# A change to a kernel

A Trainium2 kernel in raw Bass. Each change is traced through the code before it is run; then its result is given, and at the end why.

## The inputs

The reference program's inputs, by name, type and shape:

~~~text
x: float32 [8, 64, 64, 96]
L0_conv_in_proj_w: float32 [384, 96]
L0_conv_conv_w: float32 [192, 1, 3, 3]
L0_conv_conv_b: float32 [192]
L0_conv_x_proj_w: float32 [4, 38, 192]
L0_conv_dt_projs_w: float32 [4, 192, 6]
L0_conv_dt_projs_b: float32 [4, 192]
L0_conv_A_logs: float32 [768, 16]
L0_conv_Ds: float32 [768]
L0_conv_out_norm_w: float32 [192]
L0_conv_out_norm_b: float32 [192]
L0_conv_out_proj_w: float32 [96, 192]
L1_attn_Wqkv: float32 [96, 288]
L1_attn_bqkv: float32 [288]
L1_attn_Wff: float32 [96, 96]
L1_attn_bff: float32 [96]
L1_ffn_W1: float32 [384, 96]
L1_ffn_b1: float32 [384]
L1_ffn_W2: float32 [96, 384]
L1_ffn_b2: float32 [96]
~~~

## The kernel

This version passes the check below. Parts that the changes do not touch are left out, as marked.

~~~python
import concourse.bass as bass
from concourse import mybir
from contextlib import ExitStack
FP32 = mybir.dt.float32
BF16 = mybir.dt.bfloat16
FP16 = mybir.dt.float16
FP8 = mybir.dt.float8e5
ALU = mybir.AluOpType
ACT = mybir.ActivationFunctionType
ds = bass.ds
H = W = 64
L = H * W
C = 96
DI = 192
NSTATE = 16
RANK = 6
NK = 4
HEADS = 6
TILES = 3
SEG = 1024
NSEG = L // SEG
CH = 512
NCH = L // CH
SPLIT = 3
FF = 4 * C
PAD = H + 2
def at(ap, i):
    if isinstance(i, int):
        return ap[:, i]
    rest = "".join(f" d{n}" for n in range(len(ap.shape) - 2))
    if not rest:
        return ap[:, ds(i, 1)]
    names = rest.split()
    return ap[:, ds(i, 1)].rearrange(f"p o{rest} -> p (o {names[0]})" + "".join(" " + n for n in names[1:]))
# ... lines 35 to 42 left out
def phase1(nc, a, scan_in, gn, NP):
    ctx = ExitStack()
    with ctx:
# ... lines 46 to 49 left out
        ident = sb("p1_ident", [128, 128])
# ... lines 51 to 62 left out
        zeros = sb("p1_zeros", [128, SEG])
        pstat = ps("p1_pstat", [C, 2, 2])
        pproj = ps("p1_pproj", [128, 3, CH])
        pconv = ps("p1_pconv", [128, 4, CH])
        w_loaded = sem("p1_w_loaded")
        x_loaded = sem("p1_x_loaded")
# ... lines 69 to 91 left out
        def _(sp):
            for dst, src in ((w_in[:, :, :], a["w_in_x"]), (gmat[:, :], a["gmat"]), (ident[:, :], a["ident"]),
                             (taps[:, :, :], a["taps"]), (cbias[:, :], a["conv_b"])):
                sp.dma_start(dst, src).then_inc(w_loaded, 16)
            sp.sem_inc(stored0, 32)
            sp.sem_inc(stored, 48)
            with sp.Fori(0, NP) as p:
                sp.wait_ge(proj_mm, p * NJ + 1)
                for i in range(2):
                    sp.dma_start(xin[:, i, :], a["xT"][:, ds((p * 2 + i) * L, L)]).then_inc(x_loaded, 16)
                for t in range(TILES):
# ... lines 103 to 106 left out
                    sp.sem_inc(sp_tick, 1)
                    sp.wait_ge(flip_pool, q + 1)
                    for k in range(NK):
                        src = at(order[0][:, :, :], q % 2) if k == 0 else order[k][:, :]
                        dst = scan_in[ds((p * NK + k) * NSEG, NSEG), :, t, :].rearrange("s p j -> p s j")
# ... lines 112 to 120 left out
        def _(pool):
            nc.gpsimd.memset(padded[:, :, :, :], 0.0).then_inc(pad_zeroed, 1)
            nc.gpsimd.memset(zeros[:, :], 0.0).then_inc(pad_zeroed, 1)
            with pool.Fori(0, NP * TILES) as q:
                pool.wait_ge(silu_done, q * NCH + NCH + 4)
                pool.wait_ge(stored, q * 48 + 48)
                pool.sem_inc(pool_tick, 1)
                nc.gpsimd.tensor_copy(order[2][:, ::-1], at(order[0][:, :, :], q % 2)).then_inc(flip_pool, 1)
        @block.vector
        def _(dve):
            nc.vector.memset(eps[:, :], 1e-5).then_inc(diag_made, 1)
            dve.wait_ge(w_loaded, 80)
            for c in range(2):
                for tap in range(9):
                    nc.vector.tensor_scalar(diag[:, c, tap, :], ident[:, :], taps[:, c, tap:tap + 1], None,
                                            ALU.mult).then_inc(diag_made, 1)
            dve.sem_inc(proj_mm, 1)
            with dve.Fori(0, NP) as p:
                dve.wait_ge(x_loaded, p * 32 + 32)
                for i in range(2):
                    for c in range(NCH):
                        last = nc.vector.bn_stats(bst[:, i, c, :], xin[:, i, c * CH:(c + 1) * CH])
                last.then_inc(small, 1)
                dve.wait_ge(small, p * CHAIN + 1)
                dve.sem_inc(dve_tick, 1)
# ... lines 146 to 151 left out
                nc.vector.tensor_tensor(dev[:, :], mv[:, :, 0], gmean[:, :], ALU.subtract).then_inc(small, 1)
                dve.wait_ge(small, p * CHAIN + 4)
                nc.vector.tensor_tensor(dev[:, :], dev[:, :], dev[:, :], ALU.mult).then_inc(gn_done, 1)
                dve.wait_ge(gn_done, p * 3 + 1)
                nc.vector.tensor_tensor(wvar[:, :], dev[:, :], mv[:, :, 1], ALU.add).then_inc(small, 1)
                dve.wait_ge(sd_done, p + 1)
                nc.vector.reciprocal(gn[:, 0, ds(p * 2, 2)], gsd[:, :]).then_inc(gn_done, 1)
                dve.wait_ge(gn_done, p * 3 + 2)
                nc.vector.scalar_tensor_tensor(gn[:, 1, ds(p * 2, 2)], gmean[:, :], -1.0, gn[:, 0, ds(p * 2, 2)],
                                               ALU.mult, ALU.mult).then_inc(gn_done, 1)
                for t in range(TILES):
# ... lines 163 to 165 left out
                    x0 = at(order[0][:, :, :], q % 2).rearrange("p (h w) -> p w h", h=H)
# ... lines 167 to 170 left out
        def _(act):
            act.wait_ge(pad_zeroed, 1)
            act.sem_inc(proj_out, 3)
            act.sem_inc(silu_done, 4)
            with act.Fori(0, NP) as p:
# ... lines 176 to 179 left out
                for i in range(2):
                    nc.scalar.activation(xin[:, i, :], xin[:, i, :], ACT.Identity, bias=gn[:, 1, ds(p * 2 + i, 1)],
                                         scale=gn[:, 0, ds(p * 2 + i, 1)]).then_inc(normed, 1)
# ... lines 183 to 190 left out
                for j in range(NJ):
# ... lines 192 to 195 left out
                    nc.scalar.activation(at(order[0][:, :, :], (p * TILES + t) % 2)[:, c * CH:(c + 1) * CH],
# ... lines 197 to 199 left out
        def _(pe):
            pe.wait_ge(w_loaded, 80)
            pe.wait_ge(diag_made, 19)
            pe.sem_inc(conv_mm, NJ)
            with pe.Fori(0, NP) as p:
                pe.wait_ge(small, p * CHAIN + 2)
                nc.tensor.matmul(pstat[:, 0, :], gmat[:, :], mv[:, :, 0], start=True, stop=True).then_inc(stat_mm, 1)
                pe.wait_ge(small, p * CHAIN + 5)
                nc.tensor.matmul(pstat[:, 1, :], gmat[:, :], wvar[:, :], start=True, stop=True).then_inc(stat_mm, 1)
                pe.wait_ge(normed, p * 2 + 2)
                for j in range(NJ):
                    t, c = divmod(j, NCH)
                    pe.wait_ge(proj_out, p * NJ + j + 1)
                    cols = slice(c * CH, (c + 1) * CH)
                    if t < 2:
                        last = nc.tensor.matmul(pproj[:, j % 3, :], w_in[:, 0, :], xin[:, t, cols], start=True, stop=True)
                    else:
                        nc.tensor.matmul(pproj[:, j % 3, :], w_in[:, 1, :], xin[:, 0, cols], start=True, stop=False)
                        last = nc.tensor.matmul(pproj[:, j % 3, :], w_in[:, 2, :], xin[:, 1, cols], start=False, stop=True)
                    last.then_inc(proj_mm, 1)
                for j in range(NJ):
                    t, c = divmod(j, NCH)
                    if c == 0:
                        pe.wait_ge(proj_out, p * NJ + NCH * (t + 1) + 3)
                    pe.wait_ge(silu_done, p * NJ + j + 1)
                    for tap in range(9):
                        dy, dx = divmod(tap, 3)
                        last = nc.tensor.matmul(pconv[:, j % 4, :], diag[:, t // 2, tap, :],
                                                padded[:, t, 8 * c + dy:8 * c + dy + 8, dx:dx + W],
                                                start=(tap == 0), stop=(tap == 8))
                    last.then_inc(conv_mm, 1)
def phase2(nc, a, scan_in, scan_out, NP):
    NS = NP * NK * NSEG
# ... lines 233 to 240 stand in the diff
        x = sb("x", [128, 2, TILES, SEG])
        dt = sb("dt", [128, 2 * TILES, SEG])
        dtx = sb("dtx", [128, 2 * TILES, SEG])
        partsB = sb("partsB", [SPLIT * 32, 2, SEG], BF16)
        partsC = sb("partsC", [SPLIT * 32, 2, SEG], BF16)
        xdbl = sb("xdbl", [96, SEG])
        hi = sb("hi", [96, SEG], BF16)
        mid = sb("mid", [96, SEG], BF16)
        lo = sb("lo", [96, SEG], BF16)
        rest = sb("rest", [96, SEG])
        tail = sb("tail", [128, SEG])
        relu = sb("relu", [128, SEG])
        dA = sb("dA", [128, RING, SEG])
        h = sb("h", [128, RING, SEG])
        Cb = sb("Cb", [128, RING, SEG])
        prod = sb("prod", [128, RING, SEG])
        ybuf = sb("ybuf", [128, SEG])
        state = sb("state", [128, TILES * NSTATE])
        sel = sb("sel", [96, TILES, NSTATE, 128], BF16)
        ident = sb("ident", [128, 128])
        wx = sb("wx", [128, TILES, 96])
        wdt = sb("wdt", [2 * RANK, 128])
        bdt = sb("bdt", [128, NK * TILES])
        Aneg = sb("Aneg", [128, NK * TILES * NSTATE])
        bc = ps("bc", [128, 2, SEG])
        shared = ps("shared", [128, SEG])
        ysum = ps("ysum", [128, SEG])
        c_loaded = sem("c_loaded")
        a_ready = sem("a_ready")
        x_loaded = sem("x_loaded")
        wx_loaded = sem("wx_loaded")
        wdt_loaded = sem("wdt_loaded")
        parts_loaded = sem("parts_loaded")
        bc_ready = sem("bc_ready")
        shared_full = sem("shared_full")
        shared_free = sem("shared_free")
        hi_done = sem("hi_done")
        split_done = sem("split_done")
        sp_self = sem("sp_self")
        sp_done = sem("sp_done")
        dt_done = sem("dt_done")
        dtx_done = sem("dtx_done")
        exp_done = sem("exp_done")
        u_done = sem("u_done")
        scan_done = sem("scan_done")
        st_done = sem("st_done")
        st_zero = sem("st_zero")
        dve_tick = sem("dve_tick")
        p_done = sem("p_done")
        y_done = sem("y_done")
        y_evac = sem("y_evac")
        y_stored = sem("y_stored")
        block = ctx.enter_context(nc.Block())
        @block.sync
        def _(sp):
            for dst, src in ((sel[:, :, :, :], a["sel"]), (ident[:, :], a["ident"]), (bdt[:, :], a["dt_b"]),
                             (Aneg[:, :], a["A_logs"])):
                sp.dma_start(dst, src).then_inc(c_loaded, 16)
            def load_x(s, slot):
                sp.dma_start(at(x[:, :, :, :], slot), scan_in[ds(s, 1), :, :, :].rearrange("o p t j -> p (o t) j")
                             ).then_inc(x_loaded, 16)
            def order_of(s):
                return (s // NSEG) % NK
            def load_wx(s):
                sp.dma_start(wx[:, :, :], a["wx"][ds(order_of(s), 1), :, :, :].rearrange("o p t m -> p (o t) m")
                             ).then_inc(wx_loaded, 16)
            def load_wdt(q):
                sp.dma_start(wdt[:, :], a["wdt"][ds(order_of(q // TILES) * TILES + q % TILES, 1), :, :]
                             .rearrange("o p m -> (o p) m")).then_inc(wdt_loaded, 16)
            def stack_parts(slot):
                for part, src in enumerate((hi, mid, lo)):
                    for dst, row in ((partsB, 32), (partsC, 64)):
                        sp.dma_start(at(dst[32 * part:32 * part + 32, :, :], slot), src[row:row + 32, :]
                                     ).then_inc(parts_loaded, 16)
# ... lines 315 to 321 stand in the diff
            load_wx(1)
            sp.wait_ge(split_done, 3)
            stack_parts(0)
            for q in range(TILES):
                sp.wait_ge(shared_full, 2 + q)
                load_wdt(q + 1)
            sp.wait_ge(parts_loaded, 96)
            sp.wait_ge(split_done, 6)
            stack_parts(1)
            with sp.Fori(0, NS) as s:
                sp.wait_ge(dtx_done, s * TILES + TILES)
                sp.wait_ge(shared_full, s * STEP_USES + FIRST_USES)
                sp.wait_ge(x_loaded, s * 16 + 32)
                load_x(s + 2, s % 2)
# ... lines 336 to 344 stand in the diff
                stack_parts(s % 2)
            sp.wait_ge(x_loaded, 16 * (NS + 2))
# ... lines 347 to 357 stand in the diff
                        last = nc.tensor.matmul(shared[0:96, cols], wx[:, t, :], rhs,
                                                start=(t == 0), stop=(t == TILES - 1))
                last.then_inc(shared_full, 1)
            def spread_dt():
                for half in range(2):
                    cols = slice(half * CH, half * CH + CH)
                    last = nc.tensor.matmul(shared[:, cols], wdt[:, :], xdbl[0:2 * RANK, cols], start=True, stop=True)
                last.then_inc(shared_full, 1)
            def broadcast(parts, out, q, n):
                kind, slot = q % TILES, (q // TILES) % 2
                for half in range(2):
                    cols = slice(half * CH, half * CH + CH)
# ... lines 370 to 380 stand in the diff
                spread_dt()
            pe.wait_ge(wx_loaded, 32)
            pe.wait_ge(x_loaded, 32)
            pe.wait_ge(shared_free, 1 + TILES)
            project(1)
            pe.wait_ge(parts_loaded, 96)
            for n in range(LEAD):
# ... lines 388 to 443 stand in the diff
                                     ACT.Exp, scale=Aneg[:, ds(col, 1)]).then_inc(exp_done, 1)
            def take_c(n):
                nc.scalar.activation(Cb[:, n % RING, :], shared[:, :], ACT.Copy).then_inc(shared_free, 1)
            act.wait_ge(shared_full, 1)
            take_projection()
            act.wait_ge(shared_free, 1)
            nc.scalar.activation(hi[:, :], xdbl[:, :], ACT.Copy).then_inc(hi_done, 1)
            for q in range(TILES):
                act.wait_ge(shared_full, 2 + q)
# ... lines 453 to 458 stand in the diff
            act.wait_ge(shared_free, 2 + TILES)
            act.wait_ge(parts_loaded, 96)
            nc.scalar.activation(hi[:, :], xdbl[:, :], ACT.Copy).then_inc(hi_done, 1)
            act.wait_ge(dt_done, 1)
            for n in range(LEAD):
# ... lines 464 to 503 stand in the diff
                dve.wait_ge(st_zero, order + 1)
                dve.sem_inc(dve_tick, 1)
                with dve.Fori(0, NSEG) as seg:
                    with dve.Fori(0, TILES) as t:
                        q = (order * NSEG + seg) * TILES + t
                        dve.wait_ge(dtx_done, q + 1)
                        for n in range(NSTATE):
                            dve.wait_ge(bc_ready, q * NSTATE + (n + 1))
                            nc.vector.tensor_tensor(bc[:, n % 2, :], bc[:, n % 2, :],
                                                    at(dtx[:, :, :], q % (2 * TILES)),
                                                    ALU.mult).then_inc(u_done, 1)
                            dve.wait_ge(exp_done, q * NSTATE + (n + 1))
                            dve.wait_ge(p_done, q * NSTATE + (n - 3 + HP))
                            dve.wait_ge(st_done, q * (NSTATE // 2) + (n // 2 - 1 + HS))
                            dve.wait_ge(u_done, q * NSTATE + (n + 1))
                            nc.vector.tensor_tensor_scan(h[:, n % RING, :], dA[:, n % RING, :], bc[:, n % 2, :],
                                                         state[:, ds(t * NSTATE + n, 1)],
                                                         ALU.mult, ALU.add).then_inc(scan_done, 1)
            dve.wait_ge(p_done, NS * TILES * NSTATE + HP)
            dve.wait_ge(st_done, NS * TILES * NSTATE // 2 + HS)
            dve.sem_inc(scan_done, 1)
# ... lines 525 to 566 stand in the diff
        sb, ps, sem = memory(nc, ctx)
        y = [sb(f"p3_y{k}", [128, L]) for k in range(NK)]
        xc = sb("p3_xc", [128, L])
        acc = sb("p3_acc", [128, TILES, L])
        x = sb("p3_x", [C, 2, L])
        Ds = sb("p3_Ds", [128, TILES, NK])
        Dsum = sb("p3_Dsum", [128, TILES])
        w_z = sb("p3_w_z", [C, 3, 128])
        wo = sb("p3_wo", [128, TILES, C])
        norm = sb("p3_norm", [128, 2, TILES])
        meanw = sb("p3_meanw", [128, TILES, 2])
        spread = sb("p3_spread", [2, TILES, 128])
        eps = sb("p3_eps", [2, 1])
        mrow = sb("p3_mrow", [2, CH])
        sdrow = sb("p3_sdrow", [2, CH])
        rrow = sb("p3_rrow", [2, CH])
        d = sb("p3_d", [128, TILES, CH])
        sq = sb("p3_sq", [128, TILES, CH])
        gate = sb("p3_gate", [128, TILES, CH])
        xn = sb("p3_xn", [C, 2, CH])
        xo = sb("p3_xo", [C, 2, CH])
        pwide = ps("p3_pwide", [128, TILES, CH])
        pz = ps("p3_pz", [128, 2, CH])
        pout = ps("p3_pout", [C, 2, CH])
        prow = ps("p3_prow", [2, CH])
        w_loaded = sem("p3_w_loaded")
        y_loaded = sem("p3_y_loaded")
        x_loaded = sem("p3_x_loaded")
# ... lines 595 to 616 left out
        cols = lambda c: ds(c * CH, CH)
        @block.sync
        def _(sp):
# ... lines 620 to 622 left out
            sp.sem_inc(stored, 16)
            with sp.Fori(0, NP) as p:
                sp.wait_ge(xo_done, p * NCH + 1)
                for i in range(2):
                    sp.dma_start(x[:, i, :], a["xT"][:, ds((p * 2 + i) * L, L)]).then_inc(x_loaded, 16)
                for t in range(TILES):
                    sp.wait_ge(acc_step, (p * TILES + t) * 3 + 1)
                    for dst, src in ((xc, (scan_in, 0)), (y[0], (scan_out, 0)), (y[3], (scan_out, 3)),
                                     (y[1], (scan_out, 1)), (y[2], (scan_out, 2))):
                        from_ = src[0][ds((p * NK + src[1]) * NSEG, NSEG), :, t, :].rearrange("s p j -> p s j")
                        sp.dma_start(dst[:, :].rearrange("p (s j) -> p s j", s=NSEG), from_).then_inc(y_loaded, 16)
                with sp.Fori(0, NCH) as c:
                    sp.wait_ge(xo_done, p * NCH + c + 2)
                    for i in range(2):
                        sp.dma_start(x1T[:, ds((p * 2 + i) * L + c * CH, CH)], xo[:, i, :]).then_inc(stored, 16)
            sp.wait_ge(stored, 32 * NP * NCH + 16)
        @block.gpsimd
        def _(pool):
            with pool.Fori(0, NP) as p:
                with pool.Fori(0, TILES) as t:
                    q = p * TILES + t
                    pool.wait_ge(y_loaded, q * 80 + 80)
                    nc.gpsimd.tensor_tensor(y[1][:, :], y[1][:, :], y[3][:, ::-1], ALU.add).then_inc(pair_sum, 1)
                with pool.Fori(0, NCH) as c:
# ... lines 647 to 649 left out
                    nc.gpsimd.tensor_tensor(gate[:, :, :], gate[:, :, :], sq[:, :, :], ALU.mult).then_inc(g_done, 1)
        @block.vector
        def _(dve):
            nc.vector.memset(eps[:, :], 1e-5).then_inc(setup, 1)
            dve.wait_ge(w_loaded, 96)
            nc.vector.tensor_reduce(Dsum[:, :], Ds[:, :, :], mybir.AxisListType.X, ALU.add).then_inc(setup, 1)
            dve.wait_ge(setup, 2)
            dve.sem_inc(xo_done, 1)
            dve.sem_inc(acc_step, 1)
            with dve.Fori(0, NP) as p:
                with dve.Fori(0, TILES) as t:
                    q = p * TILES + t
                    dve.wait_ge(y_loaded, q * 80 + 80)
                    s = at(acc[:, :, :], t)
                    nc.vector.scalar_tensor_tensor(s, xc[:, :], Dsum[:, ds(t, 1)], y[0][:, :], ALU.mult, ALU.add
                                                   ).then_inc(acc_step, 1)
                    dve.wait_ge(acc_step, q * 3 + 2)
                    nc.vector.tensor_tensor(s, s, y[2][:, ::-1], ALU.add).then_inc(acc_step, 1)
                    dve.wait_ge(acc_step, q * 3 + 3)
                    dve.wait_ge(pair_sum, q + 1)
                    nc.vector.tensor_tensor(s.rearrange("p (h w) -> p h w", h=H), s.rearrange("p (h w) -> p h w", h=H),
                                            y[1][:, :].rearrange("p (w h) -> p h w", w=W), ALU.add).then_inc(acc_step, 1)
                with dve.Fori(0, NCH) as c:
# ... lines 673 to 675 left out
                    nc.vector.tensor_tensor(d[:, :, :], acc[:, :, cols(c)], pwide[:, :, :], ALU.subtract).then_inc(d_done, 1)
# ... lines 677 to 680 left out
                    nc.vector.tensor_tensor(d[:, :, :], d[:, :, :], pwide[:, :, :], ALU.mult).then_inc(dn_done, 1)
                    dve.wait_ge(out_mm, g + 1)
                    dve.wait_ge(x_loaded, p * 32 + 32)
                    dve.wait_ge(stored, g * 32 + 16)
                    nc.vector.tensor_tensor(xo[:, :, :], x[:, :, cols(c)], pout[:, :, :], ALU.add).then_inc(xo_done, 1)
        @block.scalar
        def _(act):
            act.wait_ge(setup, 1)
            with act.Fori(0, NP) as p:
                act.wait_ge(x_loaded, p * 32 + 32)
                with act.Fori(0, NCH) as c:
                    g = p * NCH + c
                    for i in range(2):
                        nc.scalar.activation(xn[:, i, :], x[:, i, cols(c)], ACT.Identity, bias=gn[:, 1, ds(p * 2 + i, 1)],
                                             scale=gn[:, 0, ds(p * 2 + i, 1)]).then_inc(xn_done, 1)
                    act.wait_ge(row_mm, g * 2 + 1)
                    nc.scalar.activation(mrow[:, :], prow[:, :], ACT.Copy).then_inc(mrow_done, 1)
# ... lines 698 to 709 left out
        def _(pe):
            pe.wait_ge(w_loaded, 96)
            with pe.Fori(0, NP) as p:
                pe.wait_ge(acc_step, p * 9 + 10)
                pe.sem_inc(pe_tick, 1)
                with pe.Fori(0, NCH) as c:
                    g = p * NCH + c
                    for t in range(TILES):
                        last = nc.tensor.matmul(prow[:, :], meanw[:, t, :], acc[:, t, cols(c)], start=(t == 0), stop=(t == 2))
# ... lines 719 to 743 left out
def phase4(nc, a, x1T, gram, rstd, NG):
    PERI = NCH
    ctx = ExitStack()
    with ctx:
        sb, ps, sem = memory(nc, ctx)
        ident = sb("p4_ident", [128, 128])
        eps = sb("p4_eps", [128, 1])
        xt = sb("p4_xt", [C, 2, CH])
# ... lines 752 to 755 left out
        ptok = ps("p4_ptok", [128, 2, CH])
        pgram = ps("p4_pgram", [C + 1, CH])
        w_loaded = sem("p4_w_loaded")
        setup = sem("p4_setup")
        x_loaded = sem("p4_x_loaded")
# ... lines 761 to 769 left out
        def _(sp):
            sp.dma_start(ident[:, :], a["ident"]).then_inc(w_loaded, 16)
            sp.sem_inc(x_loaded, 16)
            with sp.Fori(0, NG) as g:
                sp.wait_ge(tok_mm, g + 1)
                sp.wait_ge(x_loaded, g * 16 + 16)
                sp.dma_start(at(xt[:, :, :], g % 2), x1T[:, ds(g * CH, CH)]).then_inc(x_loaded, 16)
            sp.wait_ge(x_loaded, 16 * (NG + 1))
        @block.vector
        def _(dve):
            nc.vector.memset(eps[:, :], 1e-5).then_inc(setup, 1)
            nc.vector.memset(xh[:, :, :, C:C + 1], 1.0).then_inc(setup, 1)
            dve.sem_inc(xh_done, 2)
            with dve.Fori(0, NG) as g:
                dve.wait_ge(tok_mm, g + 3)
                tok = at(ptok[:, :, 0:4 * C], g % 2).rearrange("p (j c) -> p j c", j=4)
# ... lines 786 to 789 left out
                dve.sem_inc(dve_tick, 1)
# ... lines 791 to 794 left out
                nc.vector.reciprocal(at(rstd[:, :, :], g), sd[:, :]).then_inc(chain, 1)
                dve.wait_ge(chain, g * 3 + 3)
                dve.wait_ge(gram_mm, g + 1)
                for j in range(4):
                    last = nc.vector.tensor_scalar(at(xh[:, :, j, 0:C], g % 2), tok[:, j, :], mv[:, j, 0:1],
                                                   rstd[:, ds(g, 1), j], ALU.subtract, ALU.mult)
                last.then_inc(xh_done, 1)
        @block.scalar
        def _(act):
            act.wait_ge(setup, 1)
            act.sem_inc(gram_out, 1)
            with act.Fori(0, NG // PERI) as b:
                with act.Fori(0, PERI) as c:
# ... lines 808 to 811 left out
                nc.scalar.activation(at(gram[:, :, :], b), pgram[:, 0:C + 1], ACT.Copy).then_inc(gram_out, 1)
        @block.tensor
        def _(pe):
            pe.wait_ge(w_loaded, 16)
            pe.wait_ge(setup, 2)
            pe.sem_inc(tok_mm, 2)
            pe.sem_inc(gram_mm, 2)
            def transpose(c):
                for j in range(4):
                    last = nc.tensor.transpose(ptok[:, c % 2, j * C:(j + 1) * C], xt[:, c % 2, j::4], ident[0:C, 0:C])
# ... lines 822 to 828 left out
            with pe.Fori(0, NG // PERI) as b:
                pe.wait_ge(gram_out, b + 1)
                for c in range(PERI):
                    g = b * PERI + c
                    pe.wait_ge(x_loaded, g * 16 + 32)
# ... lines 834 to 840 left out
def phase5(nc, a, gram, att, NB):
    ctx = ExitStack()
    with ctx:
        sb, ps, sem = memory(nc, ctx)
        ident = sb("p5_ident", [128, 128])
# ... lines 846 to 854 left out
        pw = ps("p5_pw", [C + 1, CH])
# ... lines 856 to 863 left out
        def _(sp):
            for dst, src in ((ident[:, :], a["ident"]), (wq[:, :], a["wq"]), (wk[:, :], a["wk"]), (wv[:, :], a["wv"]),
# ... lines 866 to 870 left out
        def _(dve):
# ... lines 872 to 874 left out
            for b in range(NB):
                last = nc.vector.tensor_copy(att[0:C, b, 0:C], ident[0:C, 0:C])
            last.then_inc(setup, 1)
            with dve.Fori(0, NB) as b:
                dve.wait_ge(setup, b + 2)
                nc.vector.tensor_copy(one[:, :], at(gram[:, :, :], b)).then_inc(taken, 1)
# ... lines 881 to 883 left out
                nc.vector.tensor_tensor(work[0:C, 1, :], heads[:, :], pw[0:C, 0:C], ALU.mult).then_inc(out, 1)
# ... lines 885 to 889 left out
                nc.vector.tensor_tensor(at(att[C:C + 1, :, 0:C], b), work[C:C + 1, 3, :], bff[C:C + 1, :], ALU.add
                                        ).then_inc(row_out, 1)
                dve.wait_ge(mm, b * 5 + 5)
                nc.vector.tensor_copy(at(att[0:C, :, C:2 * C], b), pw[0:C, 0:C]).then_inc(out, 1)
                dve.sem_inc(setup, 1)
        @block.tensor
        def _(pe):
            pe.wait_ge(w_loaded, 128)
            with pe.Fori(0, NB) as b:
# ... lines 899 to 909 left out
def phase6(nc, a, x1T, rstd, att, out, NG):
    ctx = ExitStack()
    with ctx:
        sb, ps, sem = memory(nc, ctx)
        ident = sb("p6_ident", [128, 128])
# ... lines 915 to 925 left out
        xt = sb("p6_xt", [C + 1, 2, CH])
# ... lines 927 to 933 left out
        xq = sb("p6_xq", [C, CH], FP8)
        y16 = sb("p6_y16", [128, 3, CH], FP16)
        h16 = sb("p6_h16", [128, 3, CH], FP16)
        hq = sb("p6_hq", [128, 2, 3, CH], FP8)
# ... lines 938 to 940 left out
        patt = ps("p6_patt", [128, 2, CH])
        pxt = ps("p6_pxt", [C, CH])
        phid = ps("p6_phid", [128, 3, CH])
        pout = ps("p6_pout", [128, CH])
        w_loaded = sem("p6_w_loaded")
        setup = sem("p6_setup")
        x_loaded = sem("p6_x_loaded")
# ... lines 948 to 959 left out
        y_done = sem("p6_y_done")
# ... lines 961 to 970 left out
        def _(sp):
            for dst, src in ((ident[:, :], a["ident"]), (w1[:, :], a["w1"]), (w2[:, :, :], a["w2"]), (b1[:, :], a["b1"]),
                             (b2[:, :], a["b2"].to_broadcast([128, C]))):
                sp.dma_start(dst, src).then_inc(w_loaded, 16)
            def load(g, slot):
                sp.dma_start(xt[0:C, slot, :], x1T[:, ds(g * CH, CH)]).then_inc(x_loaded, 16)
            sp.wait_ge(setup, 1)
            sp.sem_inc(stored, 32)
            load(0, 0)
            sp.wait_ge(x_loaded, 16)
            load(1, 1)
            with sp.Fori(0, NG // 2) as i:
                for u in range(2):
                    g = i * 2 + u
                    sp.wait_ge(att_mm, g + 1)
                    sp.wait_ge(x_loaded, g * 16 + 32)
# ... lines 987 to 989 left out
                    sp.dma_start(tokens[ds(g, 1), :, :, :].rearrange("o p j c -> (o p) j c"), res[:, u, :, :]
                                 ).then_inc(stored, 16)
            sp.wait_ge(x_loaded, 16 * (NG + 2))
            sp.wait_ge(stored, 16 * (NG + 2))
        @block.gpsimd
        def _(pool):
            pool.wait_ge(setup, 10)
            pool.sem_inc(ob_done, 1)
            pool.sem_inc(res_done, 1)
            with pool.Fori(0, NG // 2) as i:
                for u in range(2):
# ... lines 1001 to 1003 left out
                    nc.gpsimd.tensor_tensor(ob16[:, :, :], o16[:, :, :], b2q[:, :, :], ALU.add).then_inc(ob_done, 1)
                    pool.wait_ge(stored, g * 16 + 16)
                    pool.wait_ge(ob_done, g + 2)
                    nc.gpsimd.tensor_tensor(res[:, u, :, :], ob16[:, :, :], at(t2[:, :, :, :], g % 4), ALU.add
                                            ).then_inc(res_done, 1)
        @block.vector
        def _(dve):
            nc.vector.memset(xt[C:C + 1, :, :], 1.0).then_inc(setup, 1)
# ... lines 1012 to 1019 left out
            def residual(g, u):
                dve.wait_ge(xb_done, g + 1)
                for j in range(4):
                    right = patt[:, j // 2, (j % 2) * 2 * C + C:(j % 2) * 2 * C + 2 * C]
                    last = nc.vector.scalar_tensor_tensor(at(t2[:, :, j, :], g % 4), right, rstd[:, ds(g % NG, 1), j],
                                                          x1b[:, j, :], ALU.mult, ALU.add)
                last.then_inc(t_done, 1)
                dve.wait_ge(t_done, g + 1)
                dve.sem_inc(dve_tick, 1)
                for j in range(4):
                    last = nc.vector.bn_stats(bst[:, j, :], at(t2[:, :, j, :], g % 4))
                last.then_inc(chain, 1)
                dve.wait_ge(chain, g * 3 + 1)
                dve.sem_inc(dve_tick, 1)
# ... lines 1034 to 1036 left out
            def normalise(g, u):
# ... lines 1038 to 1042 left out
                for j in range(4):
                    last = nc.vector.tensor_scalar(xh[:, u, j, :], at(t2[:, :, j, :], g % 4), mv[:, j, 0:1], rs[:, j:j + 1],
                                                   ALU.subtract, ALU.mult)
                last.then_inc(xh_done, 1)
            def hidden(g, u):
                dve.wait_ge(y_done, g + 1)
                for m in range(3):
                    last = nc.vector.tensor_scalar(h16[:, m, :], y16[:, m, :], b1q[:, m:m + 1], 0.0, ALU.add, ALU.max)
# ... lines 1051 to 1054 left out
                dve.sem_inc(dve_tick, 1)
# ... lines 1056 to 1061 left out
            with dve.Fori(0, NG // 2) as i:
# ... lines 1063 to 1068 left out
        def _(act):
            act.wait_ge(setup, 10)
            def split_att(g):
# ... lines 1072 to 1075 left out
                nc.scalar.activation(x1b[:, :, :].rearrange("p (k j) c -> p k j c", k=2), left, ACT.Copy).then_inc(xb_done, 1)
# ... lines 1077 to 1079 left out
            def quantise(g):
# ... lines 1081 to 1083 left out
                act.sem_inc(act_tick, 1)
                nc.scalar.activation(xq[:, :], pxt[:, :], ACT.Copy, saturate=False).then_inc(xq_done, 1)
            def hidden(g):
# ... lines 1087 to 1089 left out
                nc.scalar.activation(y16[:, :, :], phid[:, :, :], ACT.Copy).then_inc(y_done, 1)
# ... lines 1091 to 1097 left out
            with act.Fori(0, NG // 2) as i:
                for u in range(2):
# ... lines 1100 to 1103 left out
                    nc.scalar.activation(o16[:, :, :], pout[:, 0:4 * C].rearrange("p (j c) -> p j c", c=C), ACT.Copy
# ... lines 1105 to 1109 left out
        def _(pe):
            pe.wait_ge(setup, 10)
            pe.wait_ge(w_loaded, 80)
            def attend(g, u):
                pe.wait_ge(x_loaded, g * 16 + 16)
                if not (isinstance(g, int) and g < 1):
                    pe.wait_ge(t_done, g)
                for j in range(4):
                    last = nc.tensor.matmul(patt[:, j // 2, (j % 2) * 2 * C:(j % 2 + 1) * 2 * C], xt[:, u, j::4],
                                            at(att[:, :, :], (g % NG) // NCH), start=True, stop=True)
                last.then_inc(att_mm, 1)
            def transpose(g, u):
# ... lines 1122 to 1124 left out
                for j in range(4):
                    last = nc.tensor.transpose(pxt[:, j * 128:(j + 1) * 128], xh[:, u, j, :], ident[:, :])
                last.then_inc(tr_mm, 1)
            def hidden(g):
                pe.wait_ge(xq_done, g + 1)
                if not (isinstance(g, int) and g < 1):
                    pe.wait_ge(y_done, g)
                pe.sem_inc(pe_tick, 1)
# ... lines 1133 to 1139 left out
            pe.sem_inc(o_done, 1)
            with pe.Fori(0, NG // 2) as i:
                for u in range(2):
# ... lines 1143 to 1146 left out
                    pe.sem_inc(pe_tick, 1)
# ... lines 1148 to 1154 left out
def build(nc, a, out):
    B = out.shape[0]
    NP = B // 2
    NS = NP * NK * NSEG
# ... lines 1159 to 1174 left out
def kernel(**inputs):
# ... lines 1176 to 1182 left out
    def halves(w):
# ... lines 1184 to 1248 left out
~~~

## The check

Each version is built for the chip and then run in the instruction-level simulator with its race detector on. The run must end, and the outputs must be finite and agree with the reference within bounds. A version can fail by a data race, a semaphore race, a deadlock, NaN or inf, wrong values, a read of memory that it has not written, or a refusal by the build. The simulator fills memory that was never written with NaN and refuses most reads of bytes that still belong to an earlier tile.

## Change 1, to the kernel above

~~~diff
--- before.py
+++ after.py
@@ -233,8 +233,15 @@
     LEAD = 3
     RING = 4
     FIRST_USES = 2 + TILES + LEAD
-    STEP_USES = TILES * (NSTATE + 1) + 1
-    HP, HY, HE, HS = 4, 4, 1, 2
+    Z_AT = 2
+    PROJECT_AT = (4, 6)
+    DT_AT = 7
+    SPLIT_AT = (11, 13, 15)
+    STEP_USES = TILES * (NSTATE + 1) + len(PROJECT_AT)
+    HN, HP, HY, HS = 1, 4, 4, 2
+    def uses_before(s, t, n, kind, last):
+        extra = sum(1 for at_ in PROJECT_AT if at_ < n) if last else 0
+        return s * STEP_USES + t * (NSTATE + 1) + (FIRST_USES + n + (n > Z_AT) + extra + (kind != "C"))
     ctx = ExitStack()
     with ctx:
         sb, ps, sem = memory(nc, ctx)
@@ -315,7 +322,7 @@
             load_x(0, 0)
             load_wx(0)
             load_wdt(0)
-            sp.sem_inc(y_stored, 16)
+            sp.sem_inc(y_stored, 32)
             sp.wait_ge(x_loaded, 16)
             load_x(1, 1)
             sp.wait_ge(shared_full, 1)
@@ -336,9 +343,9 @@
                 load_wx(s + 2)
                 with sp.Fori(0, TILES) as t:
                     q = s * TILES + t
-                    sp.wait_ge(shared_full, s * STEP_USES + t * (NSTATE + 1) + (FIRST_USES + 4))
+                    sp.wait_ge(shared_full, uses_before(s, t, Z_AT, "z", False) + 1)
                     load_wdt(q + 4)
-                    sp.wait_ge(y_evac, q + 1 + HE)
+                    sp.wait_ge(y_evac, q + 2)
                     sp.dma_start(scan_out[ds(s, 1), :, ds(t, 1), :].rearrange("o p t j -> (o p) (t j)"), ybuf[:, :]
                                  ).then_inc(y_stored, 16)
                 sp.wait_ge(split_done, s * 3 + 9)
@@ -347,11 +354,11 @@
             sp.wait_ge(wx_loaded, 16 * (NS + 2))
             sp.wait_ge(wdt_loaded, 16 * (NS * TILES + 4))
             sp.wait_ge(parts_loaded, 96 * (NS + 2))
-            sp.wait_ge(y_stored, 16 * (NS * TILES + 1))
+            sp.wait_ge(y_stored, 16 * (NS * TILES + 2))
         @block.tensor
         def _(pe):
-            def project(slot):
-                for half in range(2):
+            def project(slot, halves=(0, 1)):
+                for half in halves:
                     cols = slice(half * CH, half * CH + CH)
                     for t in range(TILES):
                         rhs = at(x[:, :, t, :], slot)[:, cols]
@@ -370,11 +377,15 @@
                     last = nc.tensor.matmul(out[:, cols], at(sel[:, :, n, :], kind), at(parts[:, :, cols], slot),
                                             start=True, stop=True)
                 return last
-            pe.sem_inc(y_done, HY)
+            pe.sem_inc(y_done, HY - 1)
             pe.wait_ge(c_loaded, 64)
             pe.wait_ge(wx_loaded, 16)
             pe.wait_ge(x_loaded, 16)
             project(0)
+            for half in range(2):
+                last = nc.tensor.matmul(ysum[:, half * CH:half * CH + CH], ident[:, :],
+                                        x[:, 0, 0, half * CH:half * CH + CH], start=True, stop=True)
+            last.then_inc(y_done, 1)
             for t in range(TILES):
                 pe.wait_ge(wdt_loaded, 16 + 16 * t)
                 pe.wait_ge(shared_free, 1 + t)
@@ -388,56 +399,65 @@
                 pe.wait_ge(shared_free, 2 + TILES + n)
                 broadcast(partsC, shared, 0, n).then_inc(shared_full, 1)
                 if n >= 2:
-                    pe.wait_ge(scan_done, n - 1)
+                    pe.wait_ge(scan_done, n - 1 + HN)
                 broadcast(partsB, bc[:, n % 2, :], 0, n).then_inc(bc_ready, 1)
+            def tile(s, t, last):
+                q = s * TILES + t
+                for n in range(NSTATE):
+                    ahead = n + LEAD
+                    qa, na = (q, ahead) if ahead < NSTATE else (q + 1, ahead - NSTATE)
+                    if ahead == NSTATE:
+                        pe.wait_ge(parts_loaded, s * 96 + 192)
+                    pe.wait_ge(shared_free, uses_before(s, t, n, "C", last))
+                    broadcast(partsC, shared, qa, na).then_inc(shared_full, 1)
+                    pe.wait_ge(scan_done, q * NSTATE + (n + 2 + HN))
+                    broadcast(partsB, bc[:, na % 2, :], qa, na).then_inc(bc_ready, 1)
+                    if n == Z_AT:
+                        pe.wait_ge(wdt_loaded, q * 16 + 64)
+                        pe.wait_ge(shared_free, uses_before(s, t, n, "z", last))
+                        spread_dt()
+                    if last and n in PROJECT_AT:
+                        pe.wait_ge(wx_loaded, s * 16 + 48)
+                        pe.wait_ge(x_loaded, s * 16 + 48)
+                        pe.wait_ge(shared_free, uses_before(s, t, n, "projection", last))
+                        project(s % 2, (PROJECT_AT.index(n),))
+                    pe.wait_ge(p_done, q * NSTATE + (n + 1 + HP))
+                    if n == 0:
+                        pe.wait_ge(y_evac, q + 1)
+                    for half in range(2):
+                        cols = slice(half * CH, half * CH + CH)
+                        y_mm = nc.tensor.matmul(ysum[:, cols], ident[:, :], prod[:, n % RING, cols],
+                                                start=(n == 0), stop=(n == NSTATE - 1))
+                    y_mm.then_inc(y_done, 1)
             with pe.Fori(0, NS) as s:
-                with pe.Fori(0, TILES) as t:
-                    q = s * TILES + t
-                    use = s * STEP_USES + t * (NSTATE + 1) + FIRST_USES
-                    for n in range(NSTATE):
-                        ahead = n + LEAD
-                        qa, na = (q, ahead) if ahead < NSTATE else (q + 1, ahead - NSTATE)
-                        if ahead == NSTATE:
-                            pe.wait_ge(parts_loaded, s * 96 + 192)
-                        pe.wait_ge(shared_free, use + (n + (n > 2)))
-                        broadcast(partsC, shared, qa, na).then_inc(shared_full, 1)
-                        pe.wait_ge(scan_done, q * NSTATE + (n + 2))
-                        broadcast(partsB, bc[:, na % 2, :], qa, na).then_inc(bc_ready, 1)
-                        if n == 2:
-                            pe.wait_ge(wdt_loaded, q * 16 + 64)
-                            pe.wait_ge(shared_free, use + 3)
-                            spread_dt()
-                        pe.wait_ge(p_done, q * NSTATE + (n + 1 + HP))
-                        if n == 0:
-                            pe.wait_ge(y_evac, q + HE)
-                        for half in range(2):
-                            cols = slice(half * CH, half * CH + CH)
-                            last = nc.tensor.matmul(ysum[:, cols], ident[:, :], prod[:, n % RING, cols],
-                                                    start=(n == 0), stop=(n == NSTATE - 1))
-                        last.then_inc(y_done, 1)
-                pe.wait_ge(wx_loaded, s * 16 + 48)
-                pe.wait_ge(x_loaded, s * 16 + 48)
-                pe.wait_ge(shared_free, s * STEP_USES + (FIRST_USES + STEP_USES - 1))
-                project(s % 2)
+                with pe.Fori(0, TILES - 1) as t:
+                    tile(s, t, False)
+                tile(s, TILES - 1, True)
         @block.scalar
         def _(act):
+            nc.scalar.preload_act_table_set("natural_log_exp_and_others")
             act.wait_ge(c_loaded, 64)
             nc.scalar.activation(Aneg[:, :], Aneg[:, :], ACT.Exp).then_inc(a_ready, 1)
             act.wait_ge(a_ready, 1)
             nc.scalar.activation(Aneg[:, :], Aneg[:, :], ACT.Copy, scale=-1.0).then_inc(a_ready, 1)
             act.wait_ge(a_ready, 2)
-            act.sem_inc(y_evac, HE)
             act.sem_inc(st_done, HS)
-            def take_projection():
-                nc.scalar.activation(xdbl[:, :], shared[0:96, :], ACT.Copy).then_inc(shared_free, 1)
+            def take_projection(cols=slice(0, SEG)):
+                nc.scalar.activation(xdbl[:, cols], shared[0:96, cols], ACT.Copy).then_inc(shared_free, 1)
             def take_z(q):
                 col = ((q // (NSEG * TILES)) % NK) * TILES + q % TILES
                 nc.scalar.activation(tail[:, :], shared[:, :], ACT.Abs, bias=bdt[:, ds(col, 1)]).then_inc(sp_self, 1)
                 nc.scalar.activation(relu[:, :], shared[:, :], ACT.Relu, bias=bdt[:, ds(col, 1)]).then_inc(shared_free, 1)
+            def tail_exp(q):
                 act.wait_ge(sp_self, q * 2 + 1)
                 nc.scalar.activation(tail[:, :], tail[:, :], ACT.Exp, scale=-1.0).then_inc(sp_self, 1)
+            def tail_ln(q):
                 act.wait_ge(sp_self, q * 2 + 2)
                 nc.scalar.activation(tail[:, :], tail[:, :], ACT.Ln, bias=1.0).then_inc(sp_done, 1)
+            def take_y(q):
+                act.wait_ge(y_done, q * NSTATE + HY)
+                act.wait_ge(y_stored, q * 16 + 16)
+                nc.scalar.activation(ybuf[:, :], ysum[:, :], ACT.Copy).then_inc(y_evac, 1)
             def decay(q, n):
                 col = ((q // (NSEG * TILES)) % NK) * (TILES * NSTATE) + (q % TILES) * NSTATE + n
                 nc.scalar.activation(dA[:, n % RING, :], at(dt[:, :, :], q % (2 * TILES)),
@@ -453,6 +473,8 @@
                 if q:
                     act.wait_ge(dt_done, q)
                 take_z(q)
+                tail_exp(q)
+                tail_ln(q)
             act.wait_ge(shared_full, 2 + TILES)
             act.wait_ge(split_done, 3)
             take_projection()
@@ -464,40 +486,51 @@
                 decay(0, n)
                 act.wait_ge(shared_full, 3 + TILES + n)
                 take_c(n)
+            def tile(s, t, last):
+                q = s * TILES + t
+                for n in range(NSTATE):
+                    ahead = n + LEAD
+                    qa, na = (q, ahead) if ahead < NSTATE else (q + 1, ahead - NSTATE)
+                    if ahead == NSTATE:
+                        act.wait_ge(dt_done, q + 2)
+                    act.wait_ge(scan_done, q * NSTATE + (n + HN))
+                    decay(qa, na)
+                    if n == 1:
+                        take_y(q)
+                    act.wait_ge(shared_full, uses_before(s, t, n, "C", last) + 1)
+                    act.wait_ge(p_done, q * NSTATE + (n + HP))
+                    take_c(na)
+                    if n % 2:
+                        act.wait_ge(scan_done, q * NSTATE + (n + 1 + HN))
+                        nc.scalar.activation(
+                            state[:, ds(t * NSTATE + (n - 1), 2)],
+                            h[:, (n - 1) % RING:(n - 1) % RING + 2, SEG - 1:SEG].rearrange("p n o -> p (n o)"),
+                            ACT.Copy).then_inc(st_done, 1)
+                    if n == Z_AT:
+                        act.wait_ge(shared_full, uses_before(s, t, n, "z", last) + 1)
+                        act.wait_ge(dt_done, q + TILES)
+                        take_z(q + TILES)
+                    if n == Z_AT + 2:
+                        tail_exp(q + TILES)
+                    if n == Z_AT + 3:
+                        tail_ln(q + TILES)
+                    if last and n in PROJECT_AT:
+                        half = PROJECT_AT.index(n)
+                        act.wait_ge(shared_full, uses_before(s, t, n, "projection", last) + 1)
+                        act.wait_ge(split_done, s * 3 + 6)
+                        take_projection(slice(half * CH, half * CH + CH))
+                    if last and n == PROJECT_AT[1] + 1:
+                        act.wait_ge(shared_free, uses_before(s, t, n, "C", last))
+                        act.wait_ge(parts_loaded, s * 96 + 192)
+                        nc.scalar.activation(hi[:, :], xdbl[:, :], ACT.Copy).then_inc(hi_done, 1)
             with act.Fori(0, NS) as s:
-                with act.Fori(0, TILES) as t:
-                    q = s * TILES + t
-                    use = s * STEP_USES + t * (NSTATE + 1) + FIRST_USES
-                    for n in range(NSTATE):
-                        ahead = n + LEAD
-                        qa, na = (q, ahead) if ahead < NSTATE else (q + 1, ahead - NSTATE)
-                        act.wait_ge(scan_done, q * NSTATE + (n + 1))
-                        if n % 2:
-                            nc.scalar.activation(
-                                state[:, ds(t * NSTATE + (n - 1), 2)],
-                                h[:, (n - 1) % RING:(n - 1) % RING + 2, SEG - 1:SEG].rearrange("p n o -> p (n o)"),
-                                ACT.Copy).then_inc(st_done, 1)
-                        if ahead == NSTATE:
-                            act.wait_ge(dt_done, q + 2)
-                        decay(qa, na)
-                        act.wait_ge(shared_full, use + (n + (n > 2) + 1))
-                        act.wait_ge(p_done, q * NSTATE + (n + HP))
-                        take_c(na)
-                        if n == 2:
-                            act.wait_ge(shared_full, use + 4)
-                            act.wait_ge(dt_done, q + TILES)
-                            take_z(q + TILES)
-                    act.wait_ge(y_done, q * NSTATE + (NSTATE + HY))
-                    act.wait_ge(y_stored, q * 16 + 16)
-                    nc.scalar.activation(ybuf[:, :], ysum[:, :], ACT.Copy).then_inc(y_evac, 1)
-                act.wait_ge(shared_full, s * STEP_USES + (FIRST_USES + STEP_USES))
-                act.wait_ge(split_done, s * 3 + 6)
-                take_projection()
-                act.wait_ge(shared_free, s * STEP_USES + (FIRST_USES + STEP_USES))
-                act.wait_ge(parts_loaded, s * 96 + 192)
-                nc.scalar.activation(hi[:, :], xdbl[:, :], ACT.Copy).then_inc(hi_done, 1)
+                with act.Fori(0, TILES - 1) as t:
+                    tile(s, t, False)
+                tile(s, TILES - 1, True)
+            take_y(NS * TILES)
         @block.vector
         def _(dve):
+            dve.sem_inc(scan_done, HN)
             with dve.Fori(0, NP * NK) as order:
                 dve.wait_ge(st_done, order * (NSEG * TILES * NSTATE // 2) + HS)
                 nc.vector.memset(state[:, :], 0.0).then_inc(st_zero, 1)
@@ -525,42 +558,55 @@
         @block.gpsimd
         def _(pool):
             pool.sem_inc(p_done, HP)
-            def split(step):
-                nc.gpsimd.tensor_tensor(mid[:, :], xdbl[:, :], hi[:, :], ALU.subtract).then_inc(split_done, 1)
-                nc.gpsimd.tensor_tensor(rest[:, :], xdbl[:, :], hi[:, :], ALU.subtract).then_inc(split_done, 1)
-                pool.wait_ge(split_done, step * 3 + 2)
-                nc.gpsimd.tensor_tensor(lo[:, :], rest[:, :], mid[:, :], ALU.subtract).then_inc(split_done, 1)
-            def make_dt(q, xs, xt):
-                slot = q % (2 * TILES)
-                nc.gpsimd.tensor_tensor(at(dt[:, :, :], slot), tail[:, :], relu[:, :], ALU.add).then_inc(dt_done, 1)
+            def split(step, parts=3):
+                if parts in (0, 3):
+                    nc.gpsimd.tensor_tensor(mid[:, :], xdbl[:, :], hi[:, :], ALU.subtract).then_inc(split_done, 1)
+                if parts in (1, 3):
+                    nc.gpsimd.tensor_tensor(rest[:, :], xdbl[:, :], hi[:, :], ALU.subtract).then_inc(split_done, 1)
+                if parts in (2, 3):
+                    pool.wait_ge(split_done, step * 3 + 2)
+                    nc.gpsimd.tensor_tensor(lo[:, :], rest[:, :], mid[:, :], ALU.subtract).then_inc(split_done, 1)
+            def make_dt(q):
+                nc.gpsimd.tensor_tensor(at(dt[:, :, :], q % (2 * TILES)), tail[:, :], relu[:, :], ALU.add
+                                        ).then_inc(dt_done, 1)
+            def make_dtx(q, xs, xt):
                 pool.wait_ge(dt_done, q + 1)
-                nc.gpsimd.tensor_tensor(at(dtx[:, :, :], slot), at(dt[:, :, :], slot),
+                nc.gpsimd.tensor_tensor(at(dtx[:, :, :], q % (2 * TILES)), at(dt[:, :, :], q % (2 * TILES)),
                                         at(x[:, :, :, :].rearrange("p s t j -> p (s t) j"), xs * TILES + xt),
                                         ALU.mult).then_inc(dtx_done, 1)
             pool.wait_ge(hi_done, 1)
             split(0)
             for q in range(TILES):
                 pool.wait_ge(sp_done, q + 1)
-                make_dt(q, 0, q)
+                make_dt(q)
+                make_dtx(q, 0, q)
             pool.wait_ge(parts_loaded, 96)
             pool.wait_ge(hi_done, 2)
             split(1)
+            def tile(s, t, last):
+                q = s * TILES + t
+                for n in range(NSTATE):
+                    pool.wait_ge(exp_done, q * NSTATE + (n + 2))
+                    pool.wait_ge(y_done, q * NSTATE + (n - 3 + HY))
+                    pool.wait_ge(scan_done, q * NSTATE + (n + 1 + HN))
+                    nc.gpsimd.tensor_tensor(prod[:, n % RING, :], h[:, n % RING, :], Cb[:, n % RING, :],
+                                            ALU.mult).then_inc(p_done, 1)
+                    if n == DT_AT:
+                        pool.wait_ge(sp_done, q + (TILES + 1))
+                        make_dt(q + TILES)
+                    if n == DT_AT + 2:
+                        pool.wait_ge(x_loaded, s * 16 + 32)
+                        make_dtx(q + TILES, (s + 1) % 2, t)
+                    if last and n in SPLIT_AT:
+                        part = SPLIT_AT.index(n)
+                        if part == 0:
+                            pool.wait_ge(parts_loaded, s * 96 + 192)
+                            pool.wait_ge(hi_done, s + 3)
+                        split(s + 2, part)
             with pool.Fori(0, NS) as s:
-                with pool.Fori(0, TILES) as t:
-                    q = s * TILES + t
-                    for n in range(NSTATE):
-                        pool.wait_ge(exp_done, q * NSTATE + (n + 2))
-                        pool.wait_ge(y_done, q * NSTATE + (n - 3 + HY))
-                        pool.wait_ge(scan_done, q * NSTATE + (n + 1))
-                        nc.gpsimd.tensor_tensor(prod[:, n % RING, :], h[:, n % RING, :], Cb[:, n % RING, :],
-                                                ALU.mult).then_inc(p_done, 1)
-                        if n == 6:
-                            pool.wait_ge(x_loaded, s * 16 + 32)
-                            pool.wait_ge(sp_done, q + (TILES + 1))
-                            make_dt(q + TILES, (s + 1) % 2, t)
-                pool.wait_ge(parts_loaded, s * 96 + 192)
-                pool.wait_ge(hi_done, s + 3)
-                split(s + 2)
+                with pool.Fori(0, TILES - 1) as t:
+                    tile(s, t, False)
+                tile(s, TILES - 1, True)
 def phase3(nc, a, scan_in, scan_out, x1T, gn, NP):
     ctx = ExitStack()
     with ctx:
~~~

### Trace

1. The hunks in order.
- Constants: `Z_AT`, `PROJECT_AT`, `DT_AT`, `SPLIT_AT`; `STEP_USES` goes from 52 to 53; `HN` is new, `HE` goes; `uses_before` numbers the uses of `shared`.
- SP: `y_stored` starts at 32; waits on `shared_full` and `y_evac` are rewritten; the final `y_stored` count rises by 16.
- PE: `project` takes halves; a dummy matmul writes `ysum` from `x` slot 0; `tile` projects at n=4 and n=6 of the last tile; `scan_done` waits gain `HN`.
- ACT: an activation table preload; split softplus; `take_y` moves to n=1 of the next tile; the state copy follows `take_c`; half projections; `hi` at n=7; a final `take_y`.
- DVE: `dve.sem_inc(scan_done, HN)`.
- Pool: `make_dt` at n=7, `make_dtx` at n=9, `split` at n=11, 13, 15.

2. Does `uses_before` match PE's real order? The prologue uses `shared` for project, three `spread_dt`, project and three C: 8 = `FIRST_USES`. At s=0, t=0 the C uses at n=0, 1, 2 have 8, 9, 10 before them, z has 8+2+1=11, and C at n=3 has 12. In the last tile (base 34+8=42), C at n=4 has 47, projection 48, C at n=5 49, C at n=6 50, projection 51, C at n=7 52. C at n=15 has 42+15+1+2=60, so the step ends at 61=8+53. SP passes `False`, but no `PROJECT_AT` entry is below 2, so its value 12+17t is right. The count agrees throughout.

3. `scan_done` base. After scan k the value is k+2. `decay` of ahead n+3 writes dA slot (n-1)%4 and waits for n+1, so scan n-1 is complete. PE writes `bc` slot (n+3)%2 after n+3, so scan n+1 is complete. The prologue at n=2 waits for 2, so scan 0 is complete. Pool waits for n+2, so scan n is complete. The last PE wait, total+2, is met by the closing `dve.sem_inc(scan_done, 1)`.

4. Who writes `ysum` before `take_y(0)` reads it? PE starts `y_done` at 3, and the dummy matmuls cover both 512-column halves, the second adding 1. `act.wait_ge(y_done, q * NSTATE + HY)` is 4 at q=0, so it follows them. The operands are `ident` (`c_loaded` 64) and x slot 0 (`x_loaded` 16). Can `load_x(2, 0)` overwrite x under the dummy? It waits for `shared_full` 8, incremented by later PE matmuls, and the Trainium skill's TensorE page says MATMULs complete in program order. Closed.

5. `ybuf` and `y_evac`. `take_y(0)` makes `y_evac` 1, and its data is never stored. PE's first ysum write of tile q waits for q+1, after `take_y(q)`. SP stores tile q after q+2, which is `take_y(q+1)`, and that one waited for all 16 y matmuls of tile q. `take_y(q)` waits for `y_stored` 16q+16; with the base 32 this is q-1 stores, tiles 0 to q-2. At q=1 it is 32, no store needed. At the end, `take_y(NS*TILES)` supplies SP's last y_evac and the total is 16*(NS*TILES+2). Closed.

6. Deadlock through `take_y`? PE at q=0, n=0 issues C (`shared_full` 9) and B, then waits for `y_evac` 1. ACT at n=0 needs only that 9; at n=1 it needs scan 0, whose inputs come from the prologue, then takes y. For q>0, the last y matmul of q-1 is behind PE's wait for scan (q,0). That scan needs `exp_done` from ACT n=13 of q-1, `bc_ready` from PE n=13 and copies already made in q-1. Up to and including `take_y`, ACT's n=1 needs nothing that PE issues after the y_evac wait. It closes.

7. The later state copy. Scan m needs the copy of pair m//2-2: scans 4 and 5 need the n=1 copy, scan 6 the n=3 copy. The n=3 copy follows `take_z` at n=2, whose matmul is behind PE's wait for scan 3; scan 3 needs decay 3 (ACT n=0), B 3 (PE n=0) and only the previous tile's copies. At an order boundary the DVE memset waits for the n=15 copy. ACT gets there after C at n=15, which PE issues before its wait for the next tile's scan 0; PE's n=14 wait needs only scan 15. No cycle.

8. Half projections. PE reads x slot s%2 after `x_loaded` 16s+48 and wx after 16s+48; SP issues both loads at the start of step s. SP ends step s-1 after `take_y(3s)`, at n=1 of step s's first tile, well before n=4 of the last tile. Is `xdbl` still read? `spread_dt` at n=2 precedes the projection on PE, and `split_done` 3s+6 covers Pool's reads for step s+1. At n=7, ACT waits for `shared_free` 52 (s=0), which is the second half's increment. `hi` waits for `parts_loaded` 96s+192, so the previous stack has read it.

9. Splits. At n=11 Pool waits for `parts_loaded` 96s+192 and `hi_done` s+3; ACT's step s copy makes s+3. `lo` waits for 3(s+2)+2, and SP for 3s+9. Can `stack_parts(s%2)` overwrite parts while PE still broadcasts step s? PE's last read is at n=12 of the last tile; SP is held additionally by `y_evac` 3s+4, which follows the n=15 y matmul. Closed. The next readers wait at n=13 of step s+1's tiles.

10. Softplus. `take_z(q+3)` waits for `dt_done` q+3, so tail and relu have been read. Exp waits for `sp_self` 2(q+3)+1, Ln for +2, and Pool at n=7 waits for `sp_done` q+4, reached at ACT n=5. ACT does not need p7 before n=8. `make_dtx` waits for dt and x of step s+1; SP reloads that slot only after `dtx_done` 3(s+1)+3. The dt slot (q+3)%6 was last used by tile q-3.

11. Does `exp_done` n+2 still imply C n is in `Cb`? ACT issues `take_c` for n before `decay` for n+1, including across `take_y`; the PSUM page states that ScalarE's queue is strict FIFO. Cb slot (n+3)%4 is rewritten after `p_done` n+4, so p n-1 is complete. The y matmul n reads prod after n+5, and Pool reuses a slot after y n-4.

12. Operands and names. `take_y` reads PSUM and writes SBUF on ACT, and Pool touches only SBUF. `t` is the int 2 in the last tile, and the slot indices stay expressions of s or plain ints. `preload_act_table_set("natural_log_exp_and_others")` names a set that the Trainium skill's ScalarE page lists as holding exp and ln, with relu, copy and abs in every set. Whether the builder accepts the call is not visible in the printed lines. No tensor grows.

13. No fault was found. The riskiest new access is the early `take_y(0)` read of `ysum`, closed by the dummy's `last.then_inc(y_done, 1)` with `HY - 1`. Next is the parts overwrite, closed by `sp.wait_ge(y_evac, q + 2)`. The remaining doubt is the preload call. The forecast is that the version passes.

Verdict before the run: it passes the check (chance of passing: 86 in 100).

### Result

The version passed the check.

## Why change 1 passed

A near version deadlocked:

~~~text
DeadlockException: Deadlock detected!
simulate(): machine quiescent with 15 timeline(s) still parked — deadlock:
  Core 0: ACT waits for SP, SP waits for ACT.
  The program has branches, so an instruction said to be still to come may never run.
  Core 0: ACT is stuck at I-2337 (Activation, kernel.py:460): y_stored (Sem145) is 16 and must be >= 32. SP I-1387 (DMACopy, kernel.py:349) would add 16, but comes 1 instruction after I-5411, where SP is stuck.
[cut]
~~~

From that version to this one:

~~~diff
--- before.py
+++ after.py
@@ -323,5 +323,5 @@
             load_wx(0)
             load_wdt(0)
-            sp.sem_inc(y_stored, 16)
+            sp.sem_inc(y_stored, 32)
             sp.wait_ge(x_loaded, 16)
             load_x(1, 1)
@@ -355,5 +355,5 @@
             sp.wait_ge(wdt_loaded, 16 * (NS * TILES + 4))
             sp.wait_ge(parts_loaded, 96 * (NS + 2))
-            sp.wait_ge(y_stored, 16 * (NS * TILES + 1))
+            sp.wait_ge(y_stored, 16 * (NS * TILES + 2))
         @block.tensor
         def _(pe):
~~~

The easiest place to break is the loop between ACT and SP that the delayed `take_y` creates. SP stores tile q only after `sp.wait_ge(y_evac, q + 2)`, which is the increment of `take_y(q + 1)`. `take_y` itself first runs `act.wait_ge(y_stored, q * 16 + 16)`. At q=1 ACT needs `y_stored` 32, while SP's store of tile 0 needs `y_evac` 2, which that same `take_y(1)` gives.

`sp.sem_inc(y_stored, 32)` breaks the circle. `take_y(0)` needs 16 and `take_y(1)` needs 32, both met without a store. `take_y(2)` needs 48, so the store of tile 0 has completed before `ybuf`, which holds tile 0, is overwritten with tile 1: from q=2 on, each `take_y(q)` waits for the stores of tiles 0 to q-2, and `ybuf` holds tile q-2 until its copy. The closing wait `16 * (NS * TILES + 2)` counts the same base.

The near version began at 16. Its message shows ACT with `y_stored` at 16 needing 32, and SP's DMACopy I-1387 one instruction behind I-5411, where SP is stuck. I-5411 is likely the `y_evac` wait. The rule comes from the code's counts; the message confirms it.

The dummy matmuls into `ysum`, with `HY - 1` plus one increment, give the extra first `take_y` written bytes to read.

The trace in hindsight. The forecast was right. 

Step 5 decided it: with base 32, "At q=1 it is 32, no store needed", which is exactly where the near version stopped. Step 13 ranked the `ysum` read and the parts overwrite highest and did not name the `y_stored` base, although step 5 had closed it.

Step 12 left the acceptance of `preload_act_table_set` open; the pass settles that the builder takes it. Step 11 leans on ScalarE's FIFO queue for the completion of `take_c`; the simulator accepted the order, and a chip was not run.

To carry over. When a buffer's evacuation is delayed by one tile, so that an extra first copy is made and each store waits for the next copy, recount the store semaphore's starting value and its final wait, and try the first two copies by hand.
